# A change to a kernel

A Trainium2 kernel in Tile for eight cores. Each change is traced through the code before it is run; then its result is given, and at the end why.

## The inputs

From the reference program:

~~~python
kernel_name = 'mk_sandwich_d1_jaxref_r8_5f4898'
~~~

The reference program's inputs, by name, type and shape, before any split over the cores:

~~~text
L0_attn_hidden_states: bfloat16 [8, 256, 256]
L0_attn_in_proj_w: bfloat16 [10304, 256]
L0_attn_conv_w: bfloat16 [6144, 4]
L0_attn_conv_b: bfloat16 [6144]
L0_attn_dt_bias: bfloat16 [64]
L0_attn_A_log: bfloat16 [64]
L0_attn_D: bfloat16 [64]
L0_attn_norm_w: bfloat16 [4096]
L0_attn_out_proj_w: bfloat16 [256, 4096]
L0_ffn_gate_w: bfloat16 [8, 256]
L0_ffn_expert_fc1: bfloat16 [8, 176, 256]
L0_ffn_expert_fc2: bfloat16 [8, 176, 256]
L0_ffn_expert_proj: bfloat16 [8, 256, 176]
L0_ffn_shared_fc1: bfloat16 [704, 256]
L0_ffn_shared_fc2: bfloat16 [704, 256]
L0_ffn_shared_proj: bfloat16 [256, 704]
L0_ffn_shared_gate_w: bfloat16 [1, 256]
~~~

## The kernel

This version passes the check below.

~~~python
import concourse.bass as bass
import concourse.tile as tile
from concourse import mybir
from concourse.masks import make_identity
from concourse.kernels.custom_comms.mesh import (
    tile_mesh_allgather_device,
    tile_mesh_alltoall_device,
)
ACT = mybir.ActivationFunctionType
ALU = mybir.AluOpType
BF = mybir.dt.bfloat16
F32 = mybir.dt.float32
ALL = ("core_a", "core_b", "hbm")
GROUPS = [list(range(8))]
EPS = 1e-5
NB, L, HID = 8, 256, 256
H_LOC, P_HD = 8, 64
CH = H_LOC * P_HD
NPH = 4
BPP = NB // NPH
F_E, F_S = 176, 88
NCH = 17
def input_shard_spec():
    return {
        "L0_attn_dt_bias": (ALL,),
        "L0_attn_A_log": (ALL,),
        "L0_attn_D": (ALL,),
        "L0_attn_norm_w": (ALL,),
        "L0_attn_out_proj_w": (None, ALL),
        "L0_ffn_expert_fc1": (ALL, None, None),
        "L0_ffn_expert_fc2": (ALL, None, None),
        "L0_ffn_expert_proj": (None, ALL, None),
        "L0_ffn_shared_fc1": (ALL, None),
        "L0_ffn_shared_fc2": (ALL, None),
        "L0_ffn_shared_proj": (ALL, None),
    }
def bc(ap, axis, n):
    a = ap.unsqueeze(axis)
    shape = list(a.shape)
    shape[axis] = n
    return a.to_broadcast(shape)
class Kernel:
    def __init__(self, tc, ins, outs):
        self.tc, self.nc = tc, tc.nc
        self.i = {k.replace("L0_attn_", "").replace("L0_ffn_", ""): v for k, v in ins.items()}
        self.out = outs[0]
    def loads(self):
        nc, i, c = self.nc, self.i, self.cp
        pid = nc.partition_id()
        x = i["hidden_states"]
        self.xin = [c.tile([128, 4, HID], BF, name=f"xin{p}") for p in range(NPH)]
        def load_x(p, eng):
            eng.dma_start(
                out=self.xin[p][:],
                in_=x[BPP * p : BPP * (p + 1)].rearrange("b (j p) c -> p (b j) c", p=128),
            )
        w, cw, cb = i["in_proj_w"], i["conv_w"], i["conv_b"]
        self.wnat = c.tile([128, 10, HID], BF, name="wnat")
        self.wdt_nat = c.tile([8, HID], BF, name="wdt_nat")
        self.cw = c.tile([128, 6, 4], BF, name="cw")
        self.small = c.tile([128, 3, 8], BF, name="small_in")
        load_x(0, nc.sync)
        load_x(1, nc.sync)
        nc.scalar.dma_start(
            out=self.wnat[:, 8:10, :],
            in_=w[8192:10240, :].rearrange("(n r) c -> r n c", n=2)[bass.ds(pid * 128, 128)],
        )
        nc.sync.dma_start(
            out=self.wnat[:, 0:4, :],
            in_=w[bass.ds(4096 + pid * 512, 512), :].rearrange("(a p) c -> p a c", p=128),
        )
        nc.scalar.dma_start(
            out=self.cw[:, 4:6, :],
            in_=cw[4096:6144, :].rearrange("(n r) k -> r n k", n=2)[bass.ds(pid * 128, 128)],
        )
        nc.scalar.dma_start(
            out=self.cw[:, 0:4, :],
            in_=cw[bass.ds(pid * 512, 512), :].rearrange("(a p) k -> p a k", p=128),
        )
        nc.sync.dma_start(out=self.wdt_nat[:], in_=w[bass.ds(10240 + pid * 8, 8), :])
        for n, key in enumerate(("dt_bias", "A_log", "D")):
            nc.scalar.dma_start(out=self.small[:, n, :], in_=i[key][:].partition_broadcast(128))
        nc.sync.dma_start(out=self.brow[0:1, 0:CH], in_=cb[bass.ds(pid * 512, 512)].unsqueeze(0))
        nc.sync.dma_start(
            out=self.brow[0:1, CH : CH + 256].rearrange("o (n r) -> o n r", n=2),
            in_=cb[4096:6144].rearrange("(n r) -> n r", n=2)[:, bass.ds(pid * 128, 128)].unsqueeze(0),
        )
        nc.sync.dma_start(
            out=self.wnat[:, 4:8, :],
            in_=w[bass.ds(pid * 512, 512), :].rearrange("(a p) c -> p a c", p=128),
        )
        for p in range(2, NPH):
            load_x(p, nc.sync)
        self.wo_nat = c.tile([128, 2, CH], BF, name="wo_nat")
        nc.sync.dma_start(
            out=self.wo_nat[:], in_=i["out_proj_w"].rearrange("(a p) c -> p a c", p=128)
        )
        self.nw_in = c.tile([128, 4], BF, name="nw_in")
        nc.sync.dma_start(out=self.nw_in[:], in_=i["norm_w"][:].rearrange("(a p) -> p a", p=128))
        self.fcn = c.tile([88, 2, 3, HID], BF, name="fcn")
        for w_, (e, s) in enumerate((("expert_fc1", "shared_fc1"), ("expert_fc2", "shared_fc2"))):
            nc.sync.dma_start(
                out=self.fcn[:, w_, 0:2, :], in_=i[e][0].rearrange("(a p) c -> p a c", p=88)
            )
            nc.sync.dma_start(out=self.fcn[:, w_, 2, :], in_=i[s][:, :])
        self.prn = self.work.tile([32, 2112], BF, name="f_hh", bufs=2)
        nc.sync.dma_start(
            out=self.prn[:, 0:1408].rearrange("p (e f) -> p e f", e=8),
            in_=i["expert_proj"].rearrange("e c f -> c e f"),
        )
        nc.sync.dma_start(out=self.prn[:, 1408:2112], in_=i["shared_proj"][:, :])
        self.gnat = c.tile([9, HID], BF, name="gnat")
        nc.sync.dma_start(out=self.gnat[0:8, :], in_=i["gate_w"][:, :])
        nc.sync.dma_start(out=self.gnat[8:9, :], in_=i["shared_gate_w"][:, :])
        self.xres = c.tile([64, NPH, HID], BF, name="xres")
        xr = x.rearrange("(p n) l c -> n l p c", n=2)
        for n in range(2):
            nc.sync.dma_start(
                out=self.xres[32 * n : 32 * n + 32], in_=xr[n][bass.ds(pid * 32, 32)],
            )
    def consts(self):
        nc, c = self.nc, self.cp
        self.mhalf = c.tile([128, 4], F32, name="mhalf")
        nc.vector.memset(self.mhalf[:], -0.5)
        self.ident = c.tile([128, 128], BF, name="ident")
        make_identity(nc, self.ident[:])
        self.RL = c.tile([128, 8, 3, 4, 32], BF, name="RL")
        nc.gpsimd.memset(self.RL[:], 0.0)
        nc.gpsimd.memset(self.RL[:, :, 0, :, 6:9], 1.0)
        nc.gpsimd.memset(self.RL[:, :, 1, :, 0:3], 1.0)
        nc.gpsimd.memset(self.RL[:, :, 2, :, 3:6], 1.0)
        self.hnT = c.tile([128, 2, NB, L], BF, name="hnT")
        self.brow = c.tile([128, CH + 256], BF, name="brow")
        nc.vector.memset(self.brow[:], 0.0)
        self.orow = c.tile([128, 512], BF, name="orow")
        nc.vector.memset(self.orow[:], 0.0)
        nc.vector.memset(self.orow[0:1, :], 1.0)
        self.xraw = c.tile([128, 4, BPP, 3 + L], BF, name="xraw")
        nc.vector.memset(self.xraw[:, :, :, 0:3], 0.0)
        self.bcraw = c.tile([128, 2, BPP, 3 + L], BF, name="bcraw")
        nc.vector.memset(self.bcraw[:, :, :, 0:3], 0.0)
        lnw = c.tile([128, 1], F32, name="lnw")
        nc.scalar.activation(out=lnw[:], in_=self.mhalf[:, 0:1], func=ACT.Exp)
    def consts2(self):
        nc, c = self.nc, self.cp
        self.tri = c.tile([128, 128], F32, name="tri")
        nc.gpsimd.memset(self.tri[:], 1.0)
        nc.gpsimd.affine_select(
            out=self.tri[:], in_=self.tri[:], compare_op=ALU.is_ge, fill=0.0,
            base=0, pattern=[[1, 128]], channel_multiplier=-1,
        )
        self.ones32 = c.tile([128, 128], F32, name="ones32")
        nc.gpsimd.memset(self.ones32[:], 1.0)
        self.negr = c.tile([128, 4, 128], BF, name="negr")
        nc.gpsimd.memset(self.negr[0:32], 0.0)
        nc.gpsimd.affine_select(
            out=self.negr[0:32], in_=self.negr[0:32], compare_op=ALU.is_ge, fill=-1e30,
            base=0, pattern=[[32, 4], [-1, 128]], channel_multiplier=1,
        )
        for q in range(1, 4):
            nc.vector.tensor_copy(out=self.negr[32 * q : 32 * q + 32], in_=self.negr[0:32])
        self.onesb = c.tile([128, 32], BF, name="onesb")
        nc.gpsimd.memset(self.onesb[:], 1.0)
        self.meancol = c.tile([128, 1], BF, name="meancol")
        nc.gpsimd.memset(self.meancol[:], 1.0 / (32 * 4096))
    def consts3(self):
        nc, c = self.nc, self.cp
        self.sel = c.tile([9, 2112], BF, name="sel")
        nc.gpsimd.memset(self.sel[:], 1.0)
        e = self.sel[:, 0:1408]
        nc.gpsimd.affine_select(
            out=e, in_=e, compare_op=ALU.is_ge, fill=0.0, base=0,
            pattern=[[1, 1408]], channel_multiplier=-F_E,
        )
        nc.gpsimd.affine_select(
            out=e, in_=e, compare_op=ALU.is_gt, fill=0.0, base=F_E,
            pattern=[[-1, 1408]], channel_multiplier=F_E,
        )
        s = self.sel[:, 1408:2112]
        nc.gpsimd.affine_select(
            out=s, in_=s, compare_op=ALU.is_ge, fill=0.0, base=-8,
            pattern=[[0, 704]], channel_multiplier=1,
        )
    def small_consts(self):
        nc, c = self.nc, self.cp
        self.negA = c.tile([128, 8], F32, name="negA")
        ea = c.tile([128, 8], F32, name="ea")
        nc.scalar.activation(out=ea[:], in_=self.small[:, 1, :], func=ACT.Exp)
        nc.vector.tensor_scalar_mul(out=self.negA[:], in0=ea[:], scalar1=-1.0)
        self.dtb = c.tile([128, 8], F32, name="dtb")
        nc.vector.tensor_copy(out=self.dtb[:], in_=self.small[:, 0, :])
    def small_consts2(self):
        nc, c = self.nc, self.cp
        dh = c.tile([128, 8], F32, name="dh")
        nc.vector.tensor_scalar_mul(out=dh[:], in0=self.small[:, 2, :], scalar1=0.5)
        self.DI = c.tile([128, 8, 128], BF, name="DI")
        nc.gpsimd.tensor_tensor(
            out=self.DI[:], in0=bc(self.ident[:], 1, 8), in1=bc(dh[:], 2, 128), op=ALU.mult
        )
        self.nw = c.tile([128, 4], F32, name="nw")
        nc.vector.tensor_scalar_mul(out=self.nw[:], in0=self.nw_in[:], scalar1=0.5)
    def wtrans(self, name, src, n, tag, eng):
        nc = self.nc
        t = self.cp.tile([128, 2, n * 128], BF, name=name)
        ps = self.ps.tile([128, 2, n * 128], BF, name="g", bufs=4)
        for k in range(2):
            for a in range(n):
                nc.tensor.transpose(
                    out=ps[:, k, a * 128 : (a + 1) * 128],
                    in_=self.wnat[:, src + a, k * 128 : (k + 1) * 128], identity=self.ident[:],
                )
        eng(out=t[:], in_=ps[:])
        return t
    def conv_taps(self):
        nc, c = self.nc, self.cp
        self.dg = c.tile([128, 6, 4, 128], BF, name="dg")
        for a in (4, 5, 0, 1, 2, 3):
            (nc.gpsimd if a < 4 else nc.vector).tensor_tensor(
                out=self.dg[:, a], in0=bc(self.ident[:], 1, 4), in1=bc(self.cw[:, a, :], 2, 128), op=ALU.mult
            )
    def dt_weights(self):
        nc, c = self.nc, self.cp
        self.wdt = c.tile([128, 2, 8], BF, name="wdt")
        ps = self.ps.tile([128, 2, 8], BF, name="g", bufs=4)
        for k in range(2):
            nc.tensor.transpose(
                out=ps[:, k, :], in_=self.wdt_nat[:, k * 128 : (k + 1) * 128], identity=self.ident[0:8, 0:8]
            )
        nc.vector.tensor_copy(out=self.wdt[:], in_=ps[:])
    def out_weights(self):
        nc, c = self.nc, self.cp
        self.wo = c.tile([128, 4, HID], BF, name="wo")
        ps = self.ps.tile([128, 4, HID], BF, name="g", bufs=4)
        for ct in range(4):
            for a in range(2):
                nc.tensor.transpose(
                    out=ps[:, ct, a * 128 : (a + 1) * 128],
                    in_=self.wo_nat[:, a, ct * 128 : (ct + 1) * 128], identity=self.ident[:],
                )
        for ct in range(4):
            nc.vector.tensor_scalar(
                out=self.wo[:, ct, :], in0=ps[:, ct, :], scalar1=self.nw[:, ct : ct + 1], scalar2=None,
                op0=ALU.mult,
            )
    def ffn_weights(self):
        tc, nc, c = self.tc, self.nc, self.cp
        mE = c.tile([128, 4, F_E], BF, name="mE")
        mS = c.tile([128, 4, F_S], BF, name="mS")
        for w in range(2):
            ps = self.ps.tile([128, 2, 3, 88], BF, name="g", bufs=4)
            for k in range(2):
                for a in range(3):
                    nc.tensor.transpose(
                        out=ps[:, k, a, :], in_=self.fcn[:, w, a, k * 128 : (k + 1) * 128],
                        identity=self.ident[0:88, 0:88],
                    )
            nc.vector.tensor_copy(
                out=mE[:, 2 * w : 2 * w + 2, :], in_=ps[:, :, 0:2, :].rearrange("p k a f -> p k (a f)")
            )
            nc.scalar.copy(out=mS[:, 2 * w : 2 * w + 2, :], in_=ps[:, :, 2, :])
        mP = c.tile([128, NCH, 32], BF, name="mP")
        ps = self.ps.tile([128, NCH, 32], BF, name="g", bufs=4)
        for a in range(NCH):
            n = min(128, 2112 - a * 128)
            nc.tensor.transpose(
                out=ps[0:n, a, :], in_=self.prn[:, a * 128 : a * 128 + n], identity=self.ident[0:32, 0:32]
            )
        nc.vector.memset(mP[:, NCH - 1, :], 0.0)
        nc.scalar.copy(out=mP[:, 0 : NCH - 1, :], in_=ps[:, 0 : NCH - 1, :])
        nc.vector.tensor_copy(out=mP[0:64, NCH - 1, :], in_=ps[0:64, NCH - 1, :])
        self.gT = c.tile([128, 2, 9], BF, name="gT")
        ps = self.ps.tile([128, 2, 10], BF, name="g", bufs=4)
        for k in range(2):
            nc.tensor.transpose(
                out=ps[:, k, 0:9], in_=self.gnat[:, k * 128 : (k + 1) * 128], identity=self.ident[0:9, 0:9]
            )
        nc.vector.tensor_copy(out=self.gT[:], in_=ps[:, :, 0:9])
        self.fE = c.tile([128, 4, 8, F_E], BF, name="fE")
        self.fS = c.tile([128, 4, 8, F_S], BF, name="fS")
        self.pr = c.tile([128, 8, NCH * 32], BF, name="pr")
        with tc.collective(
            replica_groups=GROUPS, shared_outs=[self.fE[:], self.fS[:], self.pr[:]], sems=1
        ) as cc:
            (recv,) = cc.sems
            n = 0
            for dst, src, pat in (
                (self.fE, mE[:], "R p w f -> S p w R f"),
                (self.fS, mS[:], "R p w f -> S p w R f"),
                (self.pr, mP[:].rearrange("p a c -> p (a c)"), "R p f -> S p R f"),
            ):
                cc.remote_dma_broadcast_einops(dst[:], src, remote_sem=recv, repeat=pat)
                n += 16
            cc.wait_inc(recv, n, acquire=[self.fE[:], self.fS[:], self.pr[:]])
    def rstd(self, out, var):
        nc = self.nc
        n = out.shape[1]
        t = self.work.tile([out.shape[0], n], F32, name=f"rstd{n}", bufs=4)
        nc.vector.tensor_scalar_add(out=t[:], in0=var, scalar1=EPS)
        nc.gpsimd.tensor_tensor(out=out, in0=t[:], in1=self.mhalf[0 : out.shape[0], 0:n], op=ALU.pow)
    def ln_in(self, p):
        nc, w = self.nc, self.work
        st = w.tile([128, 4, 6], F32, name="st", bufs=2)
        mv = w.tile([128, 4, 2], F32, name="mv", bufs=2)
        rs = w.tile([128, 4], F32, name="rs", bufs=2)
        hn = w.tile([128, 4, HID], BF, name="hn", bufs=2)
        xin = self.xin[p]
        for t in range(4):
            nc.vector.bn_stats(out=st[:, t, :], in_=xin[:, t, :])
        for t in range(4):
            nc.vector.bn_aggr(out=mv[:, t, :], in_=st[:, t, :])
        self.rstd(rs[:], mv[:, :, 1])
        yield
        for t in range(4):
            nc.vector.tensor_scalar(
                out=hn[:, t, :], in0=xin[:, t, :], scalar1=mv[:, t, 0:1], scalar2=rs[:, t : t + 1],
                op0=ALU.subtract, op1=ALU.mult,
            )
        yield
        ps = self.ps.tile([128, 2, 4, 128], BF, name="g", bufs=4)
        for k in range(2):
            for t in range(4):
                nc.tensor.transpose(
                    out=ps[:, k, t, :], in_=hn[:, t, k * 128 : (k + 1) * 128], identity=self.ident[:]
                )
        nc.vector.tensor_copy(
            out=self.hnT[:, :, BPP * p : BPP * (p + 1), :],
            in_=ps[:].rearrange("p k (b j) i -> p k b (j i)", b=BPP),
        )
        yield
    def silu2(self, out, ps):
        nc = self.nc
        th = self.work.tile(list(ps.shape), F32, name="th", bufs=3)
        nc.scalar.activation(out=th[:], in_=ps, func=ACT.Tanh, scale=0.5)
        nc.vector.scalar_tensor_tensor(out=out, in0=th[:], scalar=1.0, in1=ps, op0=ALU.add, op1=ALU.mult)
    def gtile(self, p, shape, early=False):
        if early and p == 0:
            return self.ps.tile(shape, F32, name="d", bufs=4)
        return self.ps.tile(shape, F32, name="g", bufs=4)
    def project(self, p, w, lo, early=False):
        ps = self.gtile(p, [128, BPP, L], early)
        for k in range(2):
            self.nc.tensor.matmul(
                out=ps[:], lhsT=w[:, k, lo : lo + 128], rhs=self.hnT[:, k, BPP * p : BPP * (p + 1), :],
                start=(k == 0), stop=(k == 1),
            )
        return ps
    def stage_bc(self, p):
        nc, w = self.nc, self.work
        bcT = self.P[p]["bcT"] = w.tile([128, 2, BPP, L], BF, name="bcT", bufs=2)
        raw = self.bcraw
        for n in range(2):
            ps = self.project(p, self.wbc, n * 128, True)
            nc.scalar.copy(out=raw[:, n, :, 3 : 3 + L], in_=ps[:])
            yield
        for n in range(2):
            ps = self.gtile(p, [128, BPP, L])
            nc.tensor.matmul(
                out=ps[:].rearrange("p b i -> p (b i)"), lhsT=self.brow[:, CH + n * 128 : CH + (n + 1) * 128],
                rhs=self.orow[:], start=True, stop=False,
            )
            for tap in range(4):
                nc.tensor.matmul(
                    out=ps[:], lhsT=self.dg[:, 4 + n, tap], rhs=raw[:, n, :, tap : tap + L], start=False, stop=(tap == 3)
                )
            self.silu2(bcT[:, n], ps[:])
            yield
    def stage_x(self, p):
        nc, w = self.nc, self.work
        xs = self.P[p]["xs"] = w.tile([128, 2, BPP, CH], BF, name="xs", bufs=2)
        raw = self.xraw
        for ct in range(4):
            ps = self.project(p, self.wx, ct * 128, True)
            (nc.vector.tensor_copy if ct % 2 else nc.scalar.copy)(out=raw[:, ct, :, 3 : 3 + L], in_=ps[:])
            yield
        for b in range(BPP):
            for jt in range(2):
                ps = self.gtile(p, [128, 4, 128])
                nc.tensor.matmul(
                    out=ps[:].rearrange("p a c -> p (a c)"), lhsT=self.orow[:, 0:128], rhs=self.brow[:, 0:CH], start=True, stop=False
                )
                for ct in range(4):
                    for tap in range(4):
                        nc.tensor.matmul(
                            out=ps[:, ct], lhsT=raw[:, ct, b, jt * 128 + tap : jt * 128 + tap + 128],
                            rhs=self.dg[:, ct, tap], start=False, stop=(ct == 3 and tap == 3),
                        )
                self.silu2(xs[:, jt, b, :], ps[:].rearrange("p a c -> p (a c)"))
                yield
    def stage_z(self, p):
        sz = self.P[p]["sz"] = self.work.tile([128, 4, BPP, L], BF, name="sz", bufs=2)
        for ct in range(4):
            ps = self.project(p, self.wz, ct * 128)
            self.silu2(sz[:, ct], ps[:])
            yield
    def dt_pair(self, u):
        nc, c, w = self.nc, self.cp, self.work
        nt = 4 * BPP
        ps = self.ps.tile([128, nt, 8], F32, name="g", bufs=4)
        for n in range(2):
            for jt in range(2):
                for b in range(BPP):
                    t = (n * 2 + jt) * BPP + b
                    for k in range(2):
                        nc.tensor.matmul(
                            out=ps[:, t, :],
                            lhsT=self.hnT[:, k, BPP * (2 * u + n) + b, jt * 128 : jt * 128 + 128],
                            rhs=self.wdt[:, k, :], start=(k == 0), stop=(k == 1),
                        )
        sh = [128, nt, 8]
        v = w.tile(sh, F32, name="dt_v", bufs=1)
        nc.vector.tensor_tensor(out=v[:], in0=ps[:], in1=bc(self.dtb[:], 1, nt), op=ALU.add)
        na = w.tile(sh, F32, name="dt_na", bufs=1)
        nc.vector.scalar_tensor_tensor(out=na[:], in0=v[:], scalar=-1.0, in1=v[:], op0=ALU.mult, op1=ALU.min)
        e = w.tile(sh, F32, name="dt_e", bufs=1)
        nc.scalar.activation(out=e[:], in_=na[:], func=ACT.Exp)
        l = w.tile(sh, F32, name="dt_l", bufs=1)
        nc.scalar.activation(out=l[:], in_=e[:], func=ACT.Ln, bias=1.0)
        dt = w.tile(sh, F32, name="dt", bufs=1)
        nc.vector.scalar_tensor_tensor(out=dt[:], in0=v[:], scalar=0.0, in1=l[:], op0=ALU.max, op1=ALU.add)
        dA = self.dA[u] = c.tile(sh, F32, name=f"dA{u}")
        nc.vector.tensor_tensor(out=dA[:], in0=dt[:], in1=bc(self.negA[:], 1, nt), op=ALU.mult)
        dth = self.dth[u] = c.tile(sh, F32, name=f"dth{u}")
        nc.vector.tensor_scalar_mul(out=dth[:], in0=dt[:], scalar1=0.5)
    def decay(self, p):
        nc, w, P = self.nc, self.work, self.P[p]
        RL = self.RL
        if p % 2 == 0:
            dA5 = self.dA[p // 2][:].rearrange("p (u j b) h -> p u j b h", u=2, j=2)
            cs = self.ps.tile([128, 2, 2, BPP, 8], F32, name="g", bufs=4)
            nc.tensor.matmul(out=cs[:, :, 0], lhsT=self.tri[:], rhs=dA5[:, :, 0], start=True, stop=True)
            nc.tensor.matmul(out=cs[:, :, 1], lhsT=self.tri[:], rhs=dA5[:, :, 1], start=True, stop=False)
            nc.tensor.matmul(out=cs[:, :, 1], lhsT=self.ones32[:], rhs=dA5[:, :, 0], start=False, stop=True)
            Rv = RL[:, :, 0, :, 0:6].rearrange("p t q (s n) -> p t q s n", s=2)
            def part(n):
                return Rv[:, :, :, :, n]
            csv = cs[:].rearrange("p u j b (q s) -> p (u j b) q s", s=2)
            r1 = w.tile([128, 8, 4, 2], F32, name="r1", bufs=1)
            r2 = w.tile([128, 8, 4, 2], F32, name="r2", bufs=1)
            nc.vector.tensor_copy(out=part(0), in_=csv)
            nc.vector.tensor_tensor(out=r1[:], in0=csv, in1=part(0), op=ALU.subtract)
            nc.vector.tensor_copy(out=part(1), in_=r1[:])
            nc.vector.tensor_tensor(out=r2[:], in0=r1[:], in1=part(1), op=ALU.subtract)
            nc.vector.tensor_copy(out=part(2), in_=r2[:])
            for s in range(2):
                nc.vector.tensor_scalar_mul(
                    out=RL[:, :, 1 + s, :, 6:9], in0=RL[:, :, 0, :, 3 * s : 3 * s + 3], scalar1=-1.0
                )
        yield
        RLT = P["RLT"] = w.tile([128, BPP, 3, 2, 128], BF, name="RLT", bufs=2)
        for b in range(BPP):
            pt = self.ps.tile([128, 3, 2, 128], BF, name="g", bufs=4)
            for kind in range(3):
                for jt in range(2):
                    nc.tensor.transpose(
                        out=pt[:, kind, jt, :],
                        in_=RL[:, (p % 2) * 4 + jt * BPP + b, kind].rearrange("p q c -> p (q c)"), identity=self.ident[:],
                    )
            nc.vector.tensor_copy(out=RLT[:, b], in_=pt[:])
            yield
    def mix(self, p):
        nc, w, P = self.nc, self.work, self.P[p]
        bcT = P["bcT"]
        CB = P["CB"] = w.tile([128, BPP, 3, 128], BF, name="cb", bufs=2)
        for b in range(BPP):
            ps = self.ps.tile([128, 3, 128], F32, name="g", bufs=4)
            nc.tensor.matmul(
                out=ps[:, 0:2, :], lhsT=bcT[:, 0, b, 0:128], rhs=bcT[:, 1, b, :], start=True, stop=True
            )
            nc.tensor.matmul(
                out=ps[:, 2, :], lhsT=bcT[:, 0, b, 128:256], rhs=bcT[:, 1, b, 128:256], start=True, stop=True
            )
            nc.scalar.mul(out=CB[:, b], in_=ps[:], mul=0.25)
            yield
        xdt = P["xdt"] = w.tile([128, 2, BPP, CH], BF, name="xdt", bufs=2)
        for b in range(BPP):
            for jt in range(2):
                nc.gpsimd.tensor_tensor(
                    out=xdt[:, jt, b, :].rearrange("p (h e) -> p h e", h=8),
                    in0=P["xs"][:, jt, b, :].rearrange("p (h e) -> p h e", h=8),
                    in1=bc(self.dth[p // 2][:, ((p % 2) * 2 + jt) * BPP + b, :], 2, P_HD), op=ALU.mult,
                )
            yield
    def stage_b(self, p):
        nc, w, P = self.nc, self.work, self.P[p]
        RLT, CB = P["RLT"], P["CB"]
        M1, M0 = [], {}
        d = [self.ps.tile([128, BPP, 2, 128], F32, name="d", bufs=4) for _ in range(4)]
        for b in range(BPP):
            for s in range(2):
                for q in range(4):
                    r = slice(32 * q, 32 * q + 9)
                    nc.tensor.matmul(
                        out=d[q][:, b, s, :], lhsT=RLT[r, b, 1 + s, 1, :], rhs=RLT[r, b, 0, 1, :],
                        start=(b == 0 and s == 0), stop=False,
                    )
        for i in range(4):
            for q in range(4):
                r = slice(32 * q, 32 * q + 32)
                nc.tensor.matmul(
                    out=d[q][:].rearrange("p b s i -> p (b s) i")[:, :, 32 * i : 32 * i + 32],
                    lhsT=self.negr[r, i, :], rhs=bc(self.ident[r, r], 1, 4), start=False, stop=(i == 3),
                )
        for q in range(4):
            e = w.tile([128, BPP, 2, 128], BF, name="E", bufs=4)
            nc.scalar.activation(out=e[:], in_=d[q][:], func=ACT.Exp)
            m = w.tile([128, BPP, 2, 128], BF, name="M1", bufs=4)
            nc.vector.tensor_tensor(out=m[:], in0=e[:], in1=bc(CB[:, :, 2, :], 2, 2), op=ALU.mult)
            M1.append(m)
        yield
        y2 = w.tile([128, 4, BPP, L], BF, name="y2", bufs=1)
        yg = w.tile([128, 4, BPP, L], BF, name="yg", bufs=1)
        def decays(b):
            M0[b] = []
            d = [self.ps.tile([128, 2, L], F32, name="d", bufs=4) for _ in range(4)]
            for s in range(2):
                for q in range(4):
                    r = slice(32 * q, 32 * q + 9)
                    nc.tensor.matmul(
                        out=d[q][:, s, :], lhsT=RLT[r, b, 1 + s, 0, :],
                        rhs=RLT[r, b, 0].rearrange("p j i -> p (j i)"), start=(s == 0), stop=False,
                    )
            for i in range(4):
                for q in range(4):
                    r = slice(32 * q, 32 * q + 32)
                    nc.tensor.matmul(
                        out=d[q][:, :, 32 * i : 32 * i + 32],
                        lhsT=self.negr[r, i, :], rhs=bc(self.ident[r, r], 1, 2), start=False, stop=(i == 3),
                    )
            for q in range(4):
                e = w.tile([128, 2, L], BF, name="E", bufs=4)
                nc.scalar.activation(out=e[:], in_=d[q][:], func=ACT.Exp)
                m = w.tile([128, 2, L], BF, name="M0", bufs=8)
                nc.vector.tensor_tensor(
                    out=m[:], in0=e[:], in1=bc(CB[:, b, 0:2, :].rearrange("p j i -> p (j i)"), 1, 2), op=ALU.mult
                )
                M0[b].append(m)
        def outputs(b, cp):
            xs, xdt, sz = P["xs"], P["xdt"], P["sz"]
            yp = self.ps.tile([128, 2, L], F32, name="g", bufs=4)
            for cc in range(2):
                ct = 2 * cp + cc
                for n in range(4):
                    for s in range(2):
                        h = 2 * ct + s
                        hc = slice(h * P_HD, (h + 1) * P_HD)
                        o = yp[64 * s : 64 * s + 64, cc, :]
                        if n == 0:
                            nc.tensor.matmul(out=o, lhsT=xdt[:, 0, b, hc], rhs=M0[b][ct][:, s, :], start=True, stop=False)
                        elif n == 1:
                            nc.tensor.matmul(out=o[:, 128:256], lhsT=xdt[:, 1, b, hc], rhs=M1[ct][:, b, s, :], start=False, stop=False)
                        else:
                            jt = n - 2
                            nc.tensor.matmul(
                                out=o[:, jt * 128 : jt * 128 + 128], lhsT=xs[:, jt, b, hc], rhs=self.DI[:, h, :],
                                start=False, stop=(jt == 1),
                            )
            nc.scalar.activation(out=y2[:, 2 * cp : 2 * cp + 2, b, :], in_=yp[:], func=ACT.Square)
            nc.vector.tensor_tensor(
                out=yg[:, 2 * cp : 2 * cp + 2, b, :], in0=yp[:], in1=sz[:, 2 * cp : 2 * cp + 2, b, :], op=ALU.mult
            )
        for b in range(BPP):
            decays(b)
            yield
        for b in range(BPP):
            for cp in range(2):
                outputs(b, cp)
                yield
        pay = w.tile([128, 8, 3, BPP, 32], BF, name="pay", bufs=1)
        for c in range(3):
            ps = self.ps.tile([128, BPP, L], F32, name="g", bufs=4)
            for ct in range(4):
                if c < 2:
                    nc.tensor.matmul(
                        out=ps[:], lhsT=self.wo[:, ct, c * 128 : (c + 1) * 128], rhs=yg[:, ct], start=(ct == 0), stop=(ct == 3)
                    )
                else:
                    nc.tensor.matmul(
                        out=ps[32 * ct : 32 * ct + 32], lhsT=self.onesb[:], rhs=y2[:, ct], start=True, stop=True
                    )
            dst = pay[:, :, c].rearrange("p r b t -> p b r t")
            src = ps[:].rearrange("p b (r t) -> p b r t", t=32)
            if c == 0:
                nc.vector.tensor_copy(out=dst, in_=src)
            else:
                nc.scalar.copy(out=dst, in_=src)
            yield
        rx = P["rx"] = self.work.tile([128, 8, 3 * BPP * 32], BF, name="rx", bufs=3)
        tile_mesh_alltoall_device(
            self.tc, rx[:], pay[:].rearrange("p r c b t -> p r (c b t)"), replica_groups=GROUPS
        )
    def ffn(self, phases):
        nc, w = self.nc, self.work
        T = 64 * len(phases)
        ps = self.ps.tile([T, HID + 1], F32, name="g", bufs=4)
        for n, p in enumerate(phases):
            v = self.P[p]["rx"][:].rearrange("p s (c t) -> p s c t", c=3)
            tp = slice(64 * n, 64 * n + 64)
            for c in range(3):
                for s in range(8):
                    o = ps[tp, c * 128 : (c + 1) * 128] if c < 2 else ps[tp, 256:257]
                    nc.tensor.matmul(
                        out=o, lhsT=v[:, s, c, :], rhs=self.ident[:] if c < 2 else self.meancol[:],
                        start=(s == 0), stop=(s == 7),
                    )
            if n + 1 < len(phases):
                yield
        st = w.tile([T, 6], F32, name="f_st", bufs=2)
        mv = w.tile([T, 2], F32, name="f_mv", bufs=2)
        ve = w.tile([T, 1], F32, name="f_ve", bufs=2)
        nc.vector.tensor_scalar(
            out=ve[:], in0=ps[:, 256:257], scalar1=EPS, scalar2=EPS, op0=ALU.add, op1=ALU.mult
        )
        nc.vector.bn_stats(out=st[:], in_=ps[:, 0:HID])
        nc.vector.bn_aggr(out=mv[:], in_=st[:])
        nc.vector.tensor_tensor(out=ve[:], in0=ve[:], in1=mv[:, 1:2], op=ALU.add)
        ra = w.tile([T, 1], F32, name="f_ra", bufs=2)
        nc.gpsimd.tensor_tensor(out=ra[:], in0=ve[:], in1=self.mhalf[0:T, 0:1], op=ALU.pow)
        x1 = w.tile([T, HID], F32, name="x1", bufs=2)
        nc.vector.tensor_scalar(
            out=x1[:], in0=ps[:, 0:HID], scalar1=mv[:, 0:1], scalar2=ra[:], op0=ALU.subtract, op1=ALU.mult
        )
        for n, p in enumerate(phases):
            tp = slice(64 * n, 64 * n + 64)
            nc.vector.tensor_tensor(out=x1[tp], in0=x1[tp], in1=self.xres[:, p], op=ALU.add)
        st2 = w.tile([T, 6], F32, name="f_st", bufs=2)
        mv2 = w.tile([T, 2], F32, name="f_mv", bufs=2)
        nc.vector.bn_stats(out=st2[:], in_=x1[:])
        nc.vector.bn_aggr(out=mv2[:], in_=st2[:])
        r2 = w.tile([T, 1], F32, name="f_r2", bufs=2)
        self.rstd(r2[:], mv2[:, 1:2])
        hn = w.tile([T, HID], BF, name="f_hn", bufs=2)
        nc.vector.tensor_scalar(
            out=hn[:], in0=x1[:], scalar1=mv2[:, 0:1], scalar2=r2[:], op0=ALU.subtract, op1=ALU.mult
        )
        yield
        pt = self.ps.tile([128, 2, T], BF, name="g", bufs=4)
        for k in range(2):
            nc.tensor.transpose(out=pt[:, k, :], in_=hn[:, k * 128 : (k + 1) * 128], identity=self.ident[0:T, 0:T])
        hT = w.tile([128, 2, T], BF, name="f_hT", bufs=2)
        nc.vector.tensor_copy(out=hT[:], in_=pt[:])
        yield
        pl = self.ps.tile([T, 9], F32, name="g", bufs=4)
        for k in range(2):
            nc.tensor.matmul(out=pl[:], lhsT=hT[:, k, :], rhs=self.gT[:, k, :], start=(k == 0), stop=(k == 1))
        lg = w.tile([T, 9], F32, name="f_lg", bufs=2)
        nc.vector.tensor_copy(out=lg[:], in_=pl[:])
        top = w.tile([T, 8], F32, name="f_top", bufs=2)
        nc.vector.max(out=top[:], in_=lg[:, 0:8])
        nmx = w.tile([T, 1], F32, name="f_nmx", bufs=2)
        nc.vector.tensor_scalar_mul(out=nmx[:], in0=top[:, 0:1], scalar1=-1.0)
        pe = w.tile([T, 9], F32, name="f_pe", bufs=2)
        sm = w.tile([T, 1], F32, name="f_sm", bufs=2)
        nc.scalar.activation(out=pe[:, 0:8], in_=lg[:, 0:8], func=ACT.Exp, bias=nmx[:], accum_out=sm[:])
        nc.scalar.activation(out=pe[:, 8:9], in_=lg[:, 8:9], func=ACT.Exp, scale=-1.0)
        rc = w.tile([T, 2], F32, name="f_rc", bufs=2)
        nc.vector.tensor_copy(out=rc[:, 0:1], in_=sm[:])
        nc.vector.tensor_scalar_add(out=rc[:, 1:2], in0=pe[:, 8:9], scalar1=1.0)
        nc.vector.reciprocal(out=rc[:], in_=rc[:])
        cm = w.tile([T, 9], BF, name="f_cm", bufs=2)
        keep = w.tile([T, 8], F32, name="f_keep", bufs=2)
        nc.vector.tensor_scalar(
            out=keep[:], in0=lg[:, 0:8], scalar1=top[:, 1:2], scalar2=rc[:, 0:1], op0=ALU.is_ge, op1=ALU.mult
        )
        nc.vector.tensor_tensor(out=cm[:, 0:8], in0=keep[:], in1=pe[:, 0:8], op=ALU.mult)
        nc.vector.tensor_copy(out=cm[:, 8:9], in_=rc[:, 1:2])
        yield
        hh = w.tile([128, NCH, T], BF, name="f_hh", bufs=2)
        cT = w.tile([9, T], BF, name="f_cT", bufs=2)
        G = 512 // T
        groups = [(g0, min(G, NCH - g0), min(128, 2112 - g0 * 128)) for g0 in range(0, NCH, G)]
        def fcw(wk, f0, n):
            if f0 < 1408:
                return self.fE[:, wk].rearrange("p r f -> p (r f)")[:, f0 : f0 + n]
            return self.fS[:, wk].rearrange("p r f -> p (r f)")[:, f0 - 1408 : f0 - 1408 + n]
        for m, (g0, ng, n) in enumerate(groups):
            pn = "g" if m < 2 and T == 128 else "d"
            p1 = self.ps.tile([128, G, T], F32, name=pn, bufs=4)
            p2 = self.ps.tile([128, G, T], F32, name=pn, bufs=4)
            for which, pp in ((0, p1), (1, p2)):
                for a in range(ng):
                    for k in range(2):
                        nc.tensor.matmul(
                            out=pp[0:n, a, :], lhsT=fcw(2 * which + k, (g0 + a) * 128, n), rhs=hT[:, k, :],
                            start=(k == 0), stop=(k == 1),
                        )
            th = w.tile([128, G, T], F32, name="th", bufs=3)
            u = w.tile([128, G, T], BF, name="f_u", bufs=2)
            o = (slice(0, n), slice(0, ng))
            nc.scalar.activation(out=th[o], in_=p1[o], func=ACT.Tanh, scale=0.5)
            nc.vector.scalar_tensor_tensor(
                out=u[o], in0=th[o], scalar=1.0, in1=p1[o], op0=ALU.add, op1=ALU.mult
            )
            nc.vector.tensor_tensor(out=hh[0:n, g0 : g0 + ng], in0=p2[o], in1=u[o], op=ALU.mult)
            yield
            if m == min(1, len(groups) - 1):
                pc = self.ps.tile([9, T], BF, name="g", bufs=4)
                nc.tensor.transpose(out=pc[:], in_=cm[:], identity=self.ident[0:T, 0:T])
                nc.vector.tensor_copy(out=cT[:], in_=pc[:])
        for g0, ng, n in groups:
            p3 = self.ps.tile([128, G, T], F32, name="g", bufs=4)
            for a in range(ng):
                nc.tensor.matmul(
                    out=p3[0:n, a, :], lhsT=self.sel[:, (g0 + a) * 128 : (g0 + a) * 128 + n], rhs=cT[:],
                    start=True, stop=True,
                )
            v = hh[0:n, g0 : g0 + ng]
            nc.vector.scalar_tensor_tensor(
                out=v, in0=p3[0:n, 0:ng], scalar=0.5, in1=v, op0=ALU.mult, op1=ALU.mult
            )
            yield
        po = self.ps.tile([T, HID], F32, name="g", bufs=4)
        prv = self.pr[:].rearrange("p r (a c) -> p r a c", a=NCH)
        for a in range(NCH):
            n = min(128, 2112 - a * 128)
            nc.tensor.matmul(
                out=po[:].rearrange("p (r c) -> p r c", r=8), lhsT=hh[0:n, a, :], rhs=prv[0:n, :, a, :],
                start=(a == 0), stop=(a == NCH - 1),
            )
        st3 = w.tile([T, 6], F32, name="f_st", bufs=2)
        mv3 = w.tile([T, 2], F32, name="f_mv", bufs=2)
        nc.vector.bn_stats(out=st3[:], in_=po[:])
        nc.vector.bn_aggr(out=mv3[:], in_=st3[:])
        r3 = w.tile([T, 1], F32, name="f_r3", bufs=2)
        self.rstd(r3[:], mv3[:, 1:2])
        y = w.tile([T, HID], F32, name="f_y", bufs=1)
        nc.vector.tensor_scalar(
            out=y[:], in0=po[:], scalar1=mv3[:, 0:1], scalar2=r3[:], op0=ALU.subtract, op1=ALU.mult
        )
        yo = w.tile([T, HID], BF, name="f_yo", bufs=2)
        nc.vector.tensor_tensor(out=yo[:], in0=y[:], in1=x1[:], op=ALU.add)
        ev = self.work.tile([T, 8, HID], BF, name="every", bufs=2)
        tile_mesh_allgather_device(self.tc, ev[:], yo[:], "R p f -> S p R f", replica_groups=GROUPS)
        for k in range(2 * len(phases)):
            nc.sync.dma_start(
                out=self.out[2 * phases[0] + k].rearrange("(r t) c -> t r c", t=32),
                in_=ev[k * 32 : (k + 1) * 32],
            )
    def run(self):
        tc = self.tc
        with tc.tile_pool(name="const", bufs=1) as self.cp, tc.tile_pool(name="work", bufs=2) as self.work, \
                tc.tile_pool(name="ps", bufs=1, space=bass.MemoryType.PSUM) as self.ps, \
                tc.manual_schedule(engines={mybir.EngineType.PE, mybir.EngineType.Pool}):
            self.P = [{} for _ in range(NPH)]
            nc = self.nc
            self.dA, self.dth = {}, {}
            none = iter(())
            et = mybir.EngineType
            PRE = {et.DVE, et.SP, et.Activation}
            with tc.manual_schedule(engines=PRE):
                self.consts()
                self.loads()
                L0, L1 = self.ln_in(0), self.ln_in(1)
                self.wbc = self.wtrans("wbc", 8, 2, "g", nc.scalar.copy)
                next(L0)
                next(L1)
                self.dt_weights()
                self.wx = self.wtrans("wx", 0, 4, "g", nc.scalar.copy)
                next(L0)
                next(L0)
                next(L1)
                next(L1)
                self.conv_taps()
                bc0, x0, z0 = self.stage_bc(0), self.stage_x(0), self.stage_z(0)
                next(bc0)
                next(bc0)
                self.small_consts()
                self.dt_pair(0)
                for _ in range(4):
                    next(x0)
                self.consts2()
                d0, m0 = self.decay(0), self.mix(0)
                next(bc0)
                next(d0)
                next(bc0)
                self.small_consts2()
                next(x0)
                next(d0)
                next(d0)
                next(m0)
                next(m0)
                self.wz = self.wtrans("wz", 4, 4, "g", nc.scalar.copy)
                next(x0)
                next(m0)
            self.out_weights()
            for p in range(NPH):
                B = self.stage_b(p)
                C = X = Z = D = M = F = G = S = T = none
                if p + 1 < NPH:
                    C, X, Z = self.stage_bc(p + 1), self.stage_x(p + 1), self.stage_z(p + 1)
                    D, M = self.decay(p + 1), self.mix(p + 1)
                plan = "B C C X X B X X C C B D X Z B X Z B D X Z B D X Z B M M B B B M M"
                if p == 0:
                    S, T = self.ln_in(2), self.ln_in(3)
                    plan = (
                        "B x x C C B z z S T B m z z B X X B X X S T B C C B S T X Z D X Z D D B X Z B X Z M M B M M"
                    )
                if p == 1:
                    self.consts3()
                    plan = "B W C C X X B X X C C B t B B D B D B D X Z X Z X Z X Z M M B B B M M"
                if p == 2:
                    fa, fb = self.ffn((0, 1)), self.ffn((2,))
                    F = fa
                    plan = "B C C X X B X X C C B F D X Z B F X Z B D X Z B F D X Z B M M B F B B M M"
                if p == 3:
                    F, G = fa, fb
                    plan = "B F B F B F F B G B F B F B F F B G B G B"
                gens = {"B": B, "C": C, "X": X, "Z": Z, "D": D, "M": M, "F": F, "G": G, "S": S, "T": T}
                gens.update({"x": x0, "z": z0, "m": m0})
                for step in plan.split():
                    if step == "W":
                        self.ffn_weights()
                    elif step == "t":
                        self.dt_pair(1)
                    else:
                        next(gens[step], None)
                for n in "CXZDMBST":
                    for _ in gens[n]:
                        pass
            H = self.ffn((3,))
            for step in "F F F G G G H G G G G H H H H H H H H".split():
                next({"F": F, "G": G, "H": H}[step], None)
            for g in (F, G, H):
                for _ in g:
                    pass
def kernel(tc: tile.TileContext, ins: dict, outs: list) -> None:
    Kernel(tc, ins, outs).run()
~~~

## The check

Each version is built for the chip and then run in the instruction-level simulator with its race detector on. The run must end, and the outputs must be finite and agree with the reference within bounds. A version can fail by a data race, a semaphore race, a deadlock, NaN or inf, wrong values, a read of memory that it has not written, or a refusal by the build. The simulator fills memory that was never written with NaN and refuses most reads of bytes that still belong to an earlier tile. Tile gives a tile its slot at its first write; tiles of one tag take their slots in the order in which the code first writes them, while other ready work may be reordered; a deadlock over slots is found when the kernel is built.

## Change 1, to the kernel above

~~~diff
--- before.py
+++ after.py
@@ -97,7 +97,7 @@
         )
         self.nw_in = c.tile([128, 4], BF, name="nw_in")
         nc.sync.dma_start(out=self.nw_in[:], in_=i["norm_w"][:].rearrange("(a p) -> p a", p=128))
-        self.fcn = c.tile([88, 2, 3, HID], BF, name="fcn")
+        self.fcn = self.work.tile([88, 2, 3, HID], BF, name="rx", bufs=3)
         for w_, (e, s) in enumerate((("expert_fc1", "shared_fc1"), ("expert_fc2", "shared_fc2"))):
             nc.sync.dma_start(
                 out=self.fcn[:, w_, 0:2, :], in_=i[e][0].rearrange("(a p) c -> p a c", p=88)
@@ -579,7 +579,7 @@
                     )
             dst = pay[:, :, c].rearrange("p r b t -> p b r t")
             src = ps[:].rearrange("p b (r t) -> p b r t", t=32)
-            if c == 0:
+            if c == 0 and p + 1 < NPH:
                 nc.vector.tensor_copy(out=dst, in_=src)
             else:
                 nc.scalar.copy(out=dst, in_=src)
@@ -615,7 +615,7 @@
         nc.vector.tensor_tensor(out=ve[:], in0=ve[:], in1=mv[:, 1:2], op=ALU.add)
         ra = w.tile([T, 1], F32, name="f_ra", bufs=2)
         nc.gpsimd.tensor_tensor(out=ra[:], in0=ve[:], in1=self.mhalf[0:T, 0:1], op=ALU.pow)
-        x1 = w.tile([T, HID], F32, name="x1", bufs=2)
+        x1 = w.tile([T, HID], F32, name="x1", bufs=3)
         nc.vector.tensor_scalar(
             out=x1[:], in0=ps[:, 0:HID], scalar1=mv[:, 0:1], scalar2=ra[:], op0=ALU.subtract, op1=ALU.mult
         )
@@ -703,10 +703,10 @@
                     out=p3[0:n, a, :], lhsT=self.sel[:, (g0 + a) * 128 : (g0 + a) * 128 + n], rhs=cT[:],
                     start=True, stop=True,
                 )
+            cb = w.tile([128, G, T], BF, name="f_u", bufs=2)
+            nc.scalar.mul(out=cb[0:n, 0:ng], in_=p3[0:n, 0:ng], mul=0.5)
             v = hh[0:n, g0 : g0 + ng]
-            nc.vector.scalar_tensor_tensor(
-                out=v, in0=p3[0:n, 0:ng], scalar=0.5, in1=v, op0=ALU.mult, op1=ALU.mult
-            )
+            nc.vector.tensor_tensor(out=v, in0=v, in1=cb[0:n, 0:ng], op=ALU.mult)
             yield
         po = self.ps.tile([T, HID], F32, name="g", bufs=4)
         prv = self.pr[:].rearrange("p r (a c) -> p r a c", a=NCH)
@@ -803,7 +803,7 @@
                     plan = "B C C X X B X X C C B F D X Z B F X Z B D X Z B F D X Z B M M B F B B M M"
                 if p == 3:
                     F, G = fa, fb
-                    plan = "B F B F B F F B G B F B F B F F B G B G B"
+                    plan = "B F B G F B F B B F B F B B B B G G"
                 gens = {"B": B, "C": C, "X": X, "Z": Z, "D": D, "M": M, "F": F, "G": G, "S": S, "T": T}
                 gens.update({"x": x0, "z": z0, "m": m0})
                 for step in plan.split():
@@ -817,7 +817,7 @@
                     for _ in gens[n]:
                         pass
             H = self.ffn((3,))
-            for step in "F F F G G G H G G G G H H H H H H H H".split():
+            for step in "F F F F F H F G G H G H G H G G H H H H H H".split():
                 next({"F": F, "G": G, "H": H}[step], None)
             for g in (F, G, H):
                 for _ in g:
~~~

### Trace

1. The hunks, in order.
- `self.fcn` moves from the const pool to the work pool under tag `rx`, `bufs=3`, shape `[88, 2, 3, HID]` BF.
- In `stage_b`, the `c == 0` evacuation into `pay` goes to ScalarE when `p` is 3.
- `x1` goes from 2 to 3 slots.
- In `ffn`, the gate multiply becomes a ScalarE `mul` from PSUM `p3` into a new `cb` (tag `f_u`), then a VectorE `tensor_tensor` on `hh`.
- The `p == 3` plan string is changed: 10 B, 5 F, 3 G.
- The tail string is changed: 6 F, 6 G, 10 H.

2. Tag `rx`, size. An rx tile holds 8·192 = 1536 bf16, or 3072 bytes a partition; fcn holds 2·3·256 = 1536 bf16, also 3072 bytes. The slot does not grow. The const pool loses 3072 bytes and `x1` gains 256·4 = 1024, so the total falls by 2048 bytes.

3. Tag `rx`, lifetimes. First writes in code order are fcn (in `loads`), rx0, rx1, rx2, rx3: five tiles in three slots. The last reader of fcn is `in_=self.fcn[:, w, a, ...]` in `ffn_weights`, step `W` of p=1. rx0 (end of p=0) and rx1 (end of p=1) have the other two slots. rx2 (end of p=2) takes fcn's, released long before. rx3 needs rx0's slot, last read in the first F step of p=2. Does any release depend on an instruction behind its waiter? No: `W` precedes the drain of B at p=2, and F's first step precedes the drain at p=3.

4. Could a peer's remote write land in a slot whose fcn is still being transposed here? The passing code already put rx3 into a slot that rx0 had used, through the same `tile_mesh_alltoall_device`, so the receive side already had to deal with a reused local slot. The body of that helper is not printed. fcn's readers are local transposes, a whole phase before the rx2 exchange, and they are accessors of a tile Tile tracks like rx0's. All cores run one program, so the slot address is the same on each.

5. fcn's bytes. The two `nc.sync.dma_start` per `w_` fill `[:, w_, 0:2]` and `[:, w_, 2]` on all 88 partitions; the transposes read just those. `self.work` is open before `loads()`, as `prn` uses it there too. No unwritten read appears.

6. ScalarE copy at p=3. `dst` is an SBUF view with permuted free dims, and the source a PSUM tile; c = 1 and c = 2 already go this way with the same shapes. ScalarE may read PSUM and write SBUF. Only the engine changes.

7. `cb`. `p3` is a one-hot selection of bf16 `cT`, so each value is already bf16; halving is exact, and storing it in bf16 loses nothing. The product with `hh` is rounded to bf16 once, as before. Regions at T=128: G=4, groups start at 0, 4, 8, 12, 16; the last has ng=1, n=2112−2048=64. At T=64: G=8, starts 0, 8, 16, the last again n=64. `cb[0:n, 0:ng]` is written and then read with identical bounds, and `p3[0:n, a]` is written for every a < ng. Both VectorE inputs start at partition 0 in SBUF, so the quadrant hazard the Trainium skill describes for two SBUF inputs does not arise.

8. `f_u` slots. u and cb are both 512 bf16 for either T. Each is consumed by one VectorE op of its own group step, and p3 is freed by the `mul`. Two slots suffice in any interleaving of generators, since no u or cb outlives a yield.

9. Counting the F generator: yields at phase split (1), hn (2), hT (3), cm (4), five up groups (5–9), five gate groups (10–14), then the end. p=2 takes 4. The new p=3 string takes 5, reaching 9. The tail's first five F take 10–14; the sixth, after one H, runs the end.

10. G and H have yields hn, hT, cm, three up groups (4–6), three gate groups (7–9), end (10). G takes 3 in p=3 and 6 in the tail, reaching 9; its end runs in the final drain. H takes 10 in the tail, so H's allgather comes before G's. Every core has this order.

11. Early G at p=3: PE waits for rx2, whose exchange was issued in the drain of p=2 and depends only on earlier work. H's first step comes after the drain of B at p=3 likewise issued rx3. B has 10 yields, so the tenth B gives c=2 and the drain issues the exchange.

12. Slots held across yields, with three FFNs open. `x1`: H's first write precedes F's end, so F, G and H are alive together; with two slots PE order would have closed a cycle, and `bufs=3` provides the third. `f_hh`: prn, F, G, H in two slots; G takes prn's. H's first write is its fourth step, after tail F6, whose `po` matmuls release F's hh. `f_hT`: F's last reader is up group 4 in p=3; G's hT is written at the end of that plan, H's in the tail. `f_cm`: F's is read by the `pc` transpose at its seventh step, before H's third. `f_cT`: F's is last read at tail F5; H's is written at its sixth step. All are released ahead of their waiter in PE order.

13. At the end: `f_yo` and `every` have order F, H, G in two slots; G's waits on F's sends and output DMAs, which need nothing from G. `f_y`, with one slot, is consumed by the next add. `f_st` and `f_mv` are short-lived: the `mv` readers finish within their step.

14. PSUM. Tag `g` holds F's `ps` over a yield only in p=2, unchanged. In p=3 F's groups 2–4 use two `d` slots each, after the B steps whose four `d` tiles are freed by `Exp`. E has 4 slots, M0 8, and M0's readers (`outputs`) come after both `decays`. No evacuation needs a later PE instruction. Pool order follows the same code order, H's `pow` ahead of F's last one, and depends on rx3's arrival and on a slot for H's `x1`.

15. Weighing: the fifth tile in tag `rx` and the third live FFN are the riskiest places. The first closes with fcn's last read at `W` of p=1 before rx2, the second with `x1 ... bufs=3` and with F6 standing before H's fourth step. Space shrinks, operands are legal, values are unchanged. The version is expected to pass; the remaining doubt is the unseen exchange helper.

Verdict before the run: it passes the check (chance of passing: 87 in 100).

### Result

The version passed the check.

## Why change 1 passed

A near version deadlocked:

~~~text
concourse.bass_interp.DeadlockException: Deadlock detected!
Tile x1_2594 (needed by I-2595, InstTensorScalarPtr from kernel.py::619) is waiting for a slot of tag 'x1' (without tag= or offset=, a tile's tag is its name) of pool 'work' (bufs=2); all of that tag's slots are held by x1_1861, x1_2254.
If the tiles on a line above must be live at the same time, raise bufs= for their tag or give some of them another tag.
Core 0, ins I-2596, InstTensorTensor from kernel.py::624 deadlocked waiting for instruction I-2595, InstTensorScalarPtr from kernel.py::619 to complete in instruction I-2596
[cut]
~~~

From that version to this one:

~~~diff
--- before.py
+++ after.py
@@ -98,5 +98,5 @@
         self.nw_in = c.tile([128, 4], BF, name="nw_in")
         nc.sync.dma_start(out=self.nw_in[:], in_=i["norm_w"][:].rearrange("(a p) -> p a", p=128))
-        self.fcn = c.tile([88, 2, 3, HID], BF, name="fcn")
+        self.fcn = self.work.tile([88, 2, 3, HID], BF, name="rx", bufs=3)
         for w_, (e, s) in enumerate((("expert_fc1", "shared_fc1"), ("expert_fc2", "shared_fc2"))):
             nc.sync.dma_start(
@@ -616,5 +616,5 @@
         ra = w.tile([T, 1], F32, name="f_ra", bufs=2)
         nc.gpsimd.tensor_tensor(out=ra[:], in0=ve[:], in1=self.mhalf[0:T, 0:1], op=ALU.pow)
-        x1 = w.tile([T, HID], F32, name="x1", bufs=2)
+        x1 = w.tile([T, HID], F32, name="x1", bufs=3)
         nc.vector.tensor_scalar(
             out=x1[:], in0=ps[:, 0:HID], scalar1=mv[:, 0:1], scalar2=ra[:], op0=ALU.subtract, op1=ALU.mult
~~~

The weakest place is the new tail, `F F F F F H F`. F takes 4 steps in p=2, 5 in p=3 and 5 here, so H's first step follows F's 14th, while F's 15th step holds its last read of x1, the add into `yo`. F, G and H therefore need three x1 tiles at once.

The near version had `bufs=2`. The message says x1_2594 waits for a slot and that x1_1861 and x1_2254 hold both. From the code order these are likely H's, F's and G's tiles.

The unprinted rest of the cycle is likely on Pool, which `manual_schedule` keeps in code order. H's `self.rstd(r2[:], ...)` needs H's x1, and it stands ahead of F's `self.rstd(r3[:], ...)`, which F's add needs before F can free x1. The first-write order of tags `f_st` and `f_mv` points the same way, since H's `st2` and `mv2` precede F's `st3` and `mv3`.

`bufs=3` gives H a slot without F's end. The deciding rule, that a tile waits until its tag has a free slot, is in the message. In the earlier passing kernel F took 4, 8 and 3 steps, so it ended before H began and two slots were enough.

On a chip. No chip run of this version is shown, and a pass in the simulator leaves that open.

The trace in hindsight. Step 12 decided it: it found three live x1 tiles and named `bufs=3`. Its mechanism is false: "with two slots PE order would have closed a cycle". H's first step puts on PE only the matmuls into `ps`, which do not read x1. H's transposes of `hn` come in its second step, after F6, so F's `po` matmuls are not behind them. The likely cycle is Pool's two `pow` instructions or the `f_st` and `f_mv` order.

The recounted steps of F, G, H and B agree. Steps 4 and 15 leaned on the unprinted exchange helper; the pass settles that doubt for the simulator only.

To carry over. When a step string starts one generator before another ends, count the tiles of each tag that live across yields, and check whether a later tile's user precedes the releasing instruction's inputs on a queue held in code order, Pool as well as PE.
